# Two masked graph attention layers with residuals and layer normalisation

A Trainium2 kernel in raw Bass, and a series of changes to it. Each change is traced through the code, then its result is given.

The kernel keeps the adjacency matrix in `v` as signed fp8 values, 32 row tiles of 4096 columns, and works through each layer in chunks of up to eight row tiles. For every chunk, `vector` finds each row's maximum over its neighbours with `row_max` and builds diagonal matrices in `D`; the tensor engine then multiplies blocks of `v` by them into one of three rotating `zps` buffers. A step either has `vector` add the score terms after the product, or is seeded: `scalar` writes the score terms first and the product accumulates onto them. `scalar` takes the exponential into `Pm`, and the tensor engine accumulates sums and denominators in `acc`, which an epilogue on `gpsimd` or `vector` turns into normalised rows. Semaphores with counted waits order the engines against each other, and the list `users` fixes which `zps` buffer each step or side task takes.

## The inputs

The reference program's inputs, by name, type and shape:

~~~text
x: float32 [4096, 64]
adj: int32 [4096, 4096]
L0_gnn_entity_embs: float32 [4096, 64]
L0_gnn_W: float32 [64, 64]
L0_gnn_a: float32 [128, 1]
L1_gnn_weight_w: float32 [64, 64]
L1_gnn_weight_a: float32 [128, 1]
L1_gnn_bias: float32 [64]
~~~

## The kernel

This version passes the check below.

~~~python
from contextlib import ExitStack
import concourse.bass as bass
from concourse import mybir
F32 = mybir.dt.float32
BF16 = mybir.dt.bfloat16
FP8 = mybir.dt.float8e4
I8 = mybir.dt.int8
I32 = mybir.dt.int32
ALU = mybir.AluOpType
ACT = mybir.ActivationFunctionType
AX = mybir.AxisListType
P = 128
ALPHAS = (0.2, 0.01)
LN_EPS = 1e-5
PLUS_ONE_AS_INT8 = 56.0
MASK_MARGIN = 60.0
WIDTHS = ((4, 8, 8, 8, 4), (2, 6, 8, 8, 6, 2))
SEEDS = ((4, 8, 8, 4, 0), (26, 22, 18, 10, 0, 0))
def build(nc, x, adj, E, W0, a0, W1, a1, bias, out):
    N, F = x.shape
    F1 = F + 1
    G = 32
    JT = N // P
    chunks = [(l, sum(w[:c]), w[c]) for l, w in enumerate(WIDTHS) for c in range(len(w))]
    NCH = len(chunks)
    NC = len(WIDTHS[0])
    assert all(sum(w) == JT for w in WIDTHS)
    RT = max(max(w) for w in WIDTHS)
    CW = RT * P
    HALF = N // 2
    Q = 4
    QW = N // Q
    AHEAD = 2 * (WIDTHS[0][0] + 2)
    EARLY_J = 10
    LAG = 2
    SETUP_AT = 5
    GT = 4
    PB = 3
    ZB = 3
    BANK = 512
    FIRSTS = (0, NC)
    LASTS = (NC - 1, NCH - 1)
    u_scr = nc.dram_tensor("u_row_scratch", [N], BF16, kind="Internal").ap()
    s_scr = nc.dram_tensor("S_rows_scratch", [2, N], F32, kind="Internal").ap()
    with ExitStack() as ctx:
        def sb(name, shape, dt=F32):
            return ctx.enter_context(nc.sbuf_tensor(name, shape, dt))
        def sem(name):
            return ctx.enter_context(nc.semaphore(name))
        v = sb("v", [P, JT, N], FP8)
        v_bytes = v[:, :, :].bitcast(I8)
        adj_in = sb("adj_in", [P, 2, HALF], I32)
        u_row = sb("u_row", [P, N], BF16)
        S_row = sb("S_row", [P, 2, CW])
        Pm = sb("Pm", [P, PB, CW])
        VE = sb("VE", [P, JT, F])
        X = sb("X", [P, JT, F])
        junk = sb("junk", [P, 2, 5 * N // 16], I8)
        D = sb("D", [P, 2, RT, P], BF16)
        identf = sb("identf", [P, P])
        identb = sb("identb", [P, P], BF16)
        o = sb("o", [P, RT, F1])
        tAB = sb("tAB", [P, RT * (F1 + F)])
        tA = tAB[:, 0:RT * F1].rearrange("p (r f) -> p r f", f=F1)
        tB = tAB[:, RT * F1:].rearrange("p (r f) -> p r f", f=F)
        acc_sums = tAB[:, 0:CW // 2]
        acc_dens = tAB[:, CW // 2:CW // 2 + 2 * P]
        wbc = sb("wbc", [P, 4, F])
        bias_bc = sb("bias_bc", [P, F])
        W1d = sb("W1d", [P, P])
        pick = sb("pick", [P, 4])
        ones = sb("ones", [P, G])
        onesb = sb("onesb", [P, P], BF16)
        totW = sb("totW", [P, F1])
        t_col = sb("t_col", [P, JT])
        s_col = sb("s_col", [P, JT])
        S_col = sb("S_col", [P, JT])
        tau_col = sb("tau_col", [P, JT])
        ntau_col = sb("ntau_col", [P, JT])
        ebias = sb("ebias", [P, 2, JT])
        uS = sb("uS", [P, 2, JT])
        rowsU = sb("rowsU", [JT, P], BF16)
        rowsS = sb("rowsS", [JT, P])
        um = sb("um", [P, RT, Q])
        um8, T8, a8, A8, g8 = (sb(n, [P, RT]) for n in ("um8", "T8", "a8", "A8", "g8"))
        flag = sb("flag", [P, 2, RT])
        rden, tot1, mean, tot2, var, rstd, mhalf = (
            sb(n, [P, RT]) for n in ("rden", "tot1", "mean", "tot2", "var", "rstd", "mhalf"))
        ext = sb("ext", [P, 3])
        g3 = sb("g3", [P, 3])
        uoff = sb("uoff", [P, 2])
        tmin, halfR, Alo1, Alo2, Alo, K = (sb(n, [P, 1]) for n in ("tmin", "halfR", "Alo1", "Alo2", "Alo", "K"))
        tanh_bias = sb("tanh_bias", [P, 1])
        acol = sb("acol", [F, 4])
        prod = Pm[:, 0:2, :].rearrange("p a b -> p (a b)").rearrange("p (n f) -> p n f", f=F)
        xprod = S_row[:, :, :].rearrange("p a b -> p (a b)").rearrange("p (n f) -> p n f", f=F)
        arep = tB[0:F, :, :].rearrange("p a b -> p (a b)").rearrange("p (k m) -> p k m", m=P)
        wraw = o[0:F, 0:2, 0:F]
        wT = tA[0:F, 0:2, 0:F]
        wabs = tA[:, 2, 0:F]
        colsum = tA[:, 7, 0:F]
        totrep = tAB[0:F, 0:P]
        zps = ctx.enter_context(nc.psum_tensor("zps", [P, ZB, CW], F32))
        acc = ctx.enter_context(nc.psum_tensor("acc", [P, 2, BANK], F32))
        w_loaded, b_loaded, e_loaded, x_loaded = sem("w_loaded"), sem("b_loaded"), sem("e_loaded"), sem("x_loaded")
        adj_landed = [sem("adj_landed0"), sem("adj_landed1")]
        S_landed = [sem("S_landed0"), sem("S_landed1")]
        u_landed = [sem(f"u_landed{c}") for c in range(NC)]
        scr_written, out_written = sem("scr_written"), sem("out_written")
        memsets, ident_done, identb_done = sem("memsets"), sem("ident_done"), sem("identb_done")
        arep_done, wT_turned, wT_saved = sem("arep_done"), sem("wT_turned"), sem("wT_saved")
        wbc_done, wbc_saved, pick_done = sem("wbc_done"), sem("wbc_saved"), sem("pick_done")
        W1d_loaded = sem("W1d_loaded")
        S_first_written = sem("S_first_written")
        S_first_landed = [sem("S_first_landed0"), sem("S_first_landed1")]
        xprod_done, udiag_done, uspread_done, u_saved = (
            sem(n) for n in ("xprod_done", "udiag_done", "uspread_done", "u_saved"))
        ext_done, g3_done, ebias_done = sem("ext_done"), sem("g3_done"), sem("ebias_done")
        uS_ready, uS_turned, rows_saved = sem("uS_ready"), sem("uS_turned"), sem("rows_saved")
        colsum_done, tot_done, totrep_saved = sem("colsum_done"), sem("tot_done"), sem("totrep_saved")
        totW_done, totW_saved = sem("totW_done"), sem("totW_saved")
        tanh_done, max_done, D_ready = sem("tanh_done"), sem("max_done"), sem("D_ready")
        turned, z_done, exp_done, pv_done = sem("turned"), sem("z_done"), sem("exp_done"), sem("pv_done")
        seed_done = sem("seed_done")
        acc_saved, proj_done, o_saved = sem("acc_saved"), sem("proj_done"), sem("o_saved")
        flag_added, rden_done, min_done, elu_done = sem("flag_added"), sem("rden_done"), sem("min_done"), sem("elu_done")
        y_done, tot1_done, sq_done, tot2_done = sem("y_done"), sem("tot1_done"), sem("sq_done"), sem("tot2_done")
        rstd_done, new_done = sem("rstd_done"), sem("new_done")
        sprod_done, tprod_done = sem("sprod_done"), sem("tprod_done")
        dve_chain, pool_chain = sem("dve_chain"), sem("pool_chain")
        block = ctx.enter_context(nc.Block())
        def layer(C):
            return chunks[C][0]
        def R(C):
            return chunks[C][2]
        def xcols(C):
            return slice(chunks[C][1], chunks[C][1] + chunks[C][2])
        def rows(C):
            return slice(chunks[C][1] * P, (chunks[C][1] + chunks[C][2]) * P)
        def written(event):
            return 32 * min(event, NC - 1) + 16 * (event == NC)
        def early(q):
            n = chunks[NC - 1][1]
            if q == Q - 1:
                return slice(n * P, N)
            return slice(q * n // (Q - 1) * P, (q + 1) * n // (Q - 1) * P)
        def u_of(q):
            return [c for c in range(NC) if early(q).start < rows(c).stop and rows(c).start < early(q).stop]
        users = []
        for C in range(NCH):
            for J in range(JT):
                if C in FIRSTS:
                    users += [("totals", layer(C))] * (J == 2) + [("totals W", layer(C))] * (J == 5)
                else:
                    users += [("sums", C - 1)] * (J == 4) + [("rows", C - 1)] * (J == 22 and layer(C) == 0)
                users += [("step", JT * C + J)]
            if C in LASTS:
                users += [("sums", C)]
                if layer(C) == 0:
                    users += [("u", C), ("rows", C)]
        place = {user: n for n, user in enumerate(users)}
        def buf(what, number):
            return place[what, number] % ZB
        def wait_buf(eng, what, number):
            n = place[what, number]
            if n >= ZB:
                what, number = users[n - ZB]
                eng.wait_ge({"step": exp_done, "sums": o_saved, "rows": rows_saved, "totals": totrep_saved,
                             "totals W": totW_saved, "u": u_saved}[what],
                            {"rows": number + 2, "u": JT // GT + 1}.get(what, number + 1))
        seeded_steps = set()
        for C in range(NCH):
            may = [k for k in range(JT * C, JT * (C + 1)) if place["step", k] >= ZB
                   and users[place["step", k] - ZB][0] == "step" and users[place["step", k] - ZB][1] >= JT * C]
            n = SEEDS[layer(C)][C - FIRSTS[layer(C)]]
            seeded_steps |= {k for i, k in enumerate(may) if (i + 1) * n // len(may) > i * n // len(may)}
        def seeded(k):
            return k in seeded_steps
        def seeds(k):
            return sum(seeded(i) for i in range(k))
        def wait_S(eng, C):
            if C < 2:
                eng.wait_ge(S_first_landed[C], 16)
            else:
                eng.wait_ge(S_landed[C % 2], 16 * (C // 2))
        def group_tiles(C):
            return 2 if R(C) > 4 else 1
        def pieces_before(C):
            return Q * sum(R(c) for c in range(C))
        def u_bank(g):
            z = g // 2 % 2 if g < JT // GT else buf("u", NC - 1)
            return zps[:, z, g % 2 * BANK:(g % 2 + 1) * BANK]
        def udiag(g):
            return D[:, g // 2 % 2, g % 2 * GT:(g % 2 + 1) * GT, :]
        def stored(C):
            return 16 * (C - NC + 1)
        def halves_at(C, J):
            if C + 1 >= NC:
                return []
            first, end = max(AHEAD, 2 * chunks[C + 1][1]), 2 * (chunks[C + 1][1] + R(C + 1))
            return [h for h in range(first, end) if (h - first) * 27 // (end - first) == J]
        def pieces_at(C, J):
            if C + 1 == NC:
                n = (Q - 2) * R(NC)
                return [(i, i % R(NC), i // R(NC)) for i in range(n) if EARLY_J + i * (JT - EARLY_J) // n == J]
            if C + 1 == NCH:
                return []
            n = Q * R(C + 1)
            return [(i, i // Q, i % Q) for i in range(n) if i * 28 // n + 1 == J]
        def chain(eng, sem_, count):
            def link(ins):
                count[0] += 1
                ins.then_inc(sem_, 1)
                eng.wait_ge(sem_, count[0])
            return link
        @block.sync
        def _(sp):
            def load_half(H):
                if H >= 2:
                    sp.wait_ge(tanh_done, H - 1)
                sp.dma_start(adj_in[:, H % 2, :], adj[H // 2 * P:(H // 2 + 1) * P, H % 2 * HALF:(H % 2 + 1) * HALF])\
                    .then_inc(adj_landed[H % 2], 16)
            def load_S(C):
                if C >= 2:
                    sp.wait_ge(z_done, JT * (C - 1) - seeds(JT * (C - 1)))
                    sp.wait_ge(seed_done, seeds(JT * (C - 1)))
                sp.dma_start(S_row[:, C % 2, 0:R(C) * P], s_scr[layer(C):layer(C) + 1, rows(C)]
                             .broadcast_to([P, R(C) * P])).then_inc(S_landed[C % 2], 16)
            def store_rows(C):
                sp.wait_ge(rows_saved, C + 2)
                if C < NC - 1:
                    sp.dma_start(u_scr[rows(C)].rearrange("(n m) -> n m", m=P), rowsU[0:R(C), :])\
                        .then_inc(scr_written, 16)
                sp.dma_start(s_scr[1, rows(C)].rearrange("(n m) -> n m", m=P), rowsS[0:R(C), :])\
                    .then_inc(scr_written, 16)
            def load_u(C):
                sp.dma_start(u_row[:, rows(C)], u_scr[rows(C)].rearrange("(one n) -> one n", one=1)
                             .broadcast_to([P, R(C) * P])).then_inc(u_landed[C], 16)
            def store_out(C):
                sp.wait_ge(new_done, C + 1)
                sp.dma_start(out[rows(C), :].rearrange("(r p) f -> p r f", p=P), tB[:, 0:R(C), :])\
                    .then_inc(out_written, 16)
            sp.dma_start(wraw[:, 0, :], W0).then_inc(w_loaded, 16)
            for k in range(2):
                sp.dma_start(acol[:, k:k + 1], a0[k * F:(k + 1) * F, :]).then_inc(w_loaded, 16)
            sp.dma_start(VE[:, :, :], E.rearrange("(n p) f -> p n f", p=P)).then_inc(e_loaded, 16)
            for H in range(AHEAD):
                load_half(H)
            for C in range(NCH):
                for J in range(JT):
                    for H in halves_at(C, J):
                        load_half(H)
                if C == NC - 1:
                    sp.wait_ge(max_done, pieces_before(NC))
                    sp.wait_ge(scr_written, written(NC - 2))
                    for c in range(NC - 2):
                        load_u(c)
                    load_S(NC)
                    store_rows(NC - 2)
                    sp.wait_ge(scr_written, written(NC - 1))
                    load_u(NC - 2)
                    store_rows(NC - 1)
                    sp.wait_ge(scr_written, written(NC))
                    load_S(NC + 1)
                elif 1 <= C < NC:
                    store_rows(C - 1)
                    load_S(C + 1)
                elif NC < C < NCH - 1:
                    load_S(C + 1)
                if C > NC:
                    store_out(C - 1)
            store_out(NCH - 1)
            sp.wait_ge(out_written, stored(NCH - 1))
        def epilogue(eng, ns, link, C, sums=None, squares=None, inverse=None, scores=None):
            n = R(C)
            b3 = [P, n, F]
            xs = X[:, xcols(C), :]
            h, tAf, tBf = o[:, 0:n, 0:F], tA[:, 0:n, 0:F], tB[:, 0:n, :]
            def per_row(t):
                return t.unsqueeze(2).broadcast_to(b3)
            def per_feature(t):
                return t.unsqueeze(1).broadcast_to(b3)
            eng.wait_ge(totW_saved, layer(C) + 1)
            eng.wait_ge(proj_done, C + 1)
            eng.wait_ge(D_ready, C + 1)
            link(ns.tensor_tensor(tA[:, 0:n, :], flag[:, C % 2, 0:n].unsqueeze(2).broadcast_to([P, n, F1]),
                                  totW[:, :].unsqueeze(1).broadcast_to([P, n, F1]), ALU.mult))
            eng.wait_ge(o_saved, C + 1)
            ns.tensor_tensor(o[:, 0:n, :], o[:, 0:n, :], tA[:, 0:n, :], ALU.add).then_inc(flag_added, 1)
            if C in LASTS:
                reciprocal(C)
            eng.wait_ge(rden_done, C + 1)
            link(ns.tensor_tensor(h, h, per_row(rden[:, 0:n]), ALU.mult))
            if C == 0:
                eng.wait_ge(x_loaded, 16)
            link(ns.tensor_tensor(tBf, h, xs, ALU.add))
            if layer(C) == 0:
                ns.tensor_scalar(tAf, tBf, 0.0, -3.0e38, ALU.min, ALU.max).then_inc(min_done, 1)
                eng.wait_ge(min_done, C + 1)
                link(ns.tensor_tensor(tBf, tBf, tAf, ALU.subtract))
                link(ns.tensor_tensor(tBf, tBf, xs, ALU.add))
                eng.wait_ge(elu_done, C + 1)
                link(ns.tensor_scalar(h, h, 1.0, -1.0, ALU.mult, ALU.add))
                ns.tensor_tensor(tBf, tBf, h, ALU.add).then_inc(y_done, 1)
            else:
                if C == NC:
                    eng.wait_ge(b_loaded, 16)
                ns.tensor_tensor(tBf, tBf, per_feature(bias_bc[:, :]), ALU.add).then_inc(y_done, 1)
            if C in LASTS:
                sums(C)
            eng.wait_ge(tot1_done, C + 1)
            link(ns.tensor_scalar(mean[:, 0:n], tot1[:, 0:n], -1.0 / F, 0.0, ALU.mult, ALU.add))
            link(ns.tensor_tensor(tBf, tBf, per_row(mean[:, 0:n]), ALU.add))
            ns.tensor_tensor(tAf, tBf, tBf, ALU.mult).then_inc(sq_done, 1)
            (squares if C in LASTS else inverse)(C)
            eng.wait_ge(rstd_done, C + 1)
            ns.tensor_tensor(xs if layer(C) == 0 else tBf, tBf, per_row(rstd[:, 0:n]), ALU.mult).then_inc(new_done, 1)
            if layer(C) == 0:
                eng.wait_ge(new_done, C + 1)
                ns.tensor_tensor(tAf, xs, per_feature(wbc[:, 2, :]), ALU.mult).then_inc(sprod_done, 1)
                ns.tensor_tensor(tBf, xs, per_feature(wbc[:, 3, :]), ALU.mult).then_inc(tprod_done, 1)
                if C in LASTS:
                    scores(C)
        def reciprocal(C):
            nc.vector.wait_ge(flag_added, C + 1)
            nc.vector.reciprocal(rden[:, 0:R(C)], o[:, 0:R(C), F]).then_inc(rden_done, 1)
        @block.gpsimd
        def _(pool):
            link = chain(pool, pool_chain, [0])
            g = nc.gpsimd
            g.memset(identf[:, :], 0.0).then_inc(ident_done, 1)
            g.memset(W1d[:, :], 0.0).then_inc(memsets, 1)
            g.memset(totW[:, F:F1], float(N)).then_inc(memsets, 1)
            g.memset(ones[:, :], 1.0).then_inc(memsets, 1)
            g.memset(onesb[:, :], 1.0).then_inc(memsets, 1)
            g.memset(mhalf[:, :], -0.5).then_inc(memsets, 1)
            pool.wait_ge(ident_done, 1)
            g.affine_select(out=identf[:, :], in_=identf[:, :], compare_op=ALU.not_equal, fill=1.0,
                            base=0, pattern=[[-1, P]], channel_multiplier=1).then_inc(ident_done, 1)
            def inverse(C):
                pool.wait_ge(tot2_done, C + 1)
                link(g.tensor_scalar(var[:, 0:R(C)], tot2[:, 0:R(C)], 1.0 / F, LN_EPS, ALU.mult, ALU.add))
                g.tensor_tensor(rstd[:, 0:R(C)], var[:, 0:R(C)], mhalf[:, 0:R(C)], ALU.pow).then_inc(rstd_done, 1)
            def extremes(l):
                pool.wait_ge(ext_done, l + 1)
                g.partition_all_reduce(g3[:, :], ext[:, :], P, bass.bass_isa.ReduceOp.max).then_inc(g3_done, 1)
            pool.wait_ge(wbc_saved, 1)
            pool.wait_ge(x_loaded, 16)
            g.tensor_tensor(xprod, X[:, :, :], wbc[:, 0, :].unsqueeze(1).broadcast_to([P, JT, F]), ALU.mult)\
                .then_inc(xprod_done, 1)
            extremes(0)
            pool.wait_ge(rows_saved, 1)
            pool.dma_start(s_scr[0, :].rearrange("(n m) -> n m", m=P), rowsS[:, :]).then_inc(S_first_written, 16)
            pool.wait_ge(S_first_written, 16)
            for C in range(2):
                pool.dma_start(S_row[:, C, 0:R(C) * P], s_scr[0:1, rows(C)].broadcast_to([P, R(C) * P]))\
                    .then_inc(S_first_landed[C], 16)
            pool.wait_ge(memsets, 5)
            for C in range(NCH):
                if C in LASTS:
                    inverse(C)
                else:
                    epilogue(pool, g, link, C, inverse=inverse)
                if C == NC - 1:
                    extremes(1)
        @block.scalar
        def _(act):
            a = nc.scalar
            act.dma_start(wraw[:, 1, :], W1).then_inc(w_loaded, 16)
            for k in range(2):
                act.dma_start(acol[:, 2 + k:3 + k], a1[k * F:(k + 1) * F, :]).then_inc(w_loaded, 16)
            act.dma_start(X[:, :, :], x.rearrange("(n p) f -> p n f", p=P)).then_inc(x_loaded, 16)
            act.wait_ge(memsets, 1)
            for half in range(2):
                act.dma_start(W1d[half * F:(half + 1) * F, half * F:(half + 1) * F], W1).then_inc(W1d_loaded, 16)
            act.dma_start(bias_bc[:, :], bias.rearrange("(one f) -> one f", one=1).broadcast_to([P, F]))\
                .then_inc(b_loaded, 16)
            def convert(H):
                act.wait_ge(adj_landed[H % 2], 16 * (H // 2 + 1))
                a.activation(v[:, H // 2, H % 2 * HALF:(H % 2 + 1) * HALF], adj_in[:, H % 2, :], ACT.Tanh,
                             bias=tanh_bias[:, :], scale=40.0, saturate=False).then_inc(tanh_done, 1)
            def save_rows(C):
                act.wait_ge(uS_turned, C + 2)
                if C:
                    act.wait_ge(scr_written, written(C))
                else:
                    act.wait_ge(S_first_written, 16)
                if C < NC - 1:
                    a.activation(rowsU[0:R(C), :], zps[0:R(C), buf("rows", C), 0:P], ACT.Copy)
                a.activation(rowsS[0:R(C), :], zps[0:R(C), buf("rows", C), BANK:BANK + P], ACT.Copy)\
                    .then_inc(rows_saved, 1)
            def save_u(g, sl):
                act.wait_ge(uspread_done, g + 1)
                a.activation(u_row[:, sl], u_bank(g)[:, 0:sl.stop - sl.start], ACT.Copy).then_inc(u_saved, 1)
            def save_totals(l):
                act.wait_ge(tot_done, l + 1)
                a.activation(totrep, zps[0:F, buf("totals", l), 0:1].broadcast_to([F, P]), ACT.Copy)\
                    .then_inc(totrep_saved, 1)
            def save_totals_W(l):
                act.wait_ge(totW_done, l + 1)
                if l:
                    act.wait_ge(flag_added, NC)
                a.activation(totW[:, 0:F], zps[:, buf("totals W", l), 0:F], ACT.Copy)\
                    .then_inc(totW_saved, 1)
            def save_acc(C):
                act.wait_ge(pv_done, JT * (C + 1))
                if 1 <= C <= NC:
                    act.wait_ge(uS_ready, C + 1)
                if C > NC:
                    act.wait_ge(out_written, stored(C - 1))
                w, n = R(C) // 2 * P, group_tiles(C)
                a.activation(acc_sums[:, 0:w], acc[:, 0, 0:w], ACT.Copy)
                groups = R(C) // n * G
                a.activation(acc_dens[0:groups, 0:n * P], acc[0:groups, 1, 0:n * P], ACT.Copy)\
                    .then_inc(acc_saved, 1)
            def save_o(C):
                act.wait_ge(proj_done, C + 1)
                if C:
                    act.wait_ge(new_done, C)
                h, n = R(C) // 2, group_tiles(C)
                groups = R(C) // n
                z = zps[:, buf("sums", C), :]
                for s in range(2):
                    a.activation(o[:, s * h:(s + 1) * h, 0:F], z[:, 0:h * P]
                                 .rearrange("p (r s f) -> p s r f", s=2, f=F)[:, s], ACT.Copy)
                a.activation(o[:, 0:R(C), F].rearrange("p (q r) -> p r q", r=n),
                             z[:, BANK:BANK + 4 * n].rearrange("p (r q) -> p r q", q=4)[:, :, 0:groups],
                             ACT.Copy).then_inc(o_saved, 1)
            def elu_exp(C):
                act.wait_ge(min_done, C + 1)
                a.activation(o[:, 0:R(C), 0:F], tA[:, 0:R(C), 0:F], ACT.Exp).then_inc(elu_done, 1)
            act.wait_ge(identb_done, 1)
            for H in range(SETUP_AT):
                convert(H)
            for g in range(JT // GT):
                save_u(g, slice(g * GT * P, (g + 1) * GT * P))
            for H in range(SETUP_AT, AHEAD):
                convert(H)
            for C in range(NCH):
                act.wait_ge(ebias_done, 3 * (layer(C) + 1))
                wait_S(act, C)
                for J in range(JT):
                    k = JT * C + J
                    if C not in FIRSTS:
                        if J == 2:
                            save_acc(C - 1)
                        if J == 5:
                            save_o(C - 1)
                        if J == 10 and layer(C) == 0:
                            elu_exp(C - 1)
                        if J == 23 and layer(C) == 0:
                            save_rows(C - 1)
                    elif J == 3:
                        save_totals(layer(C))
                    elif J == 6:
                        save_totals_W(layer(C))
                    for H in halves_at(C, J):
                        convert(H)
                    if J + 1 < JT and seeded(k + 1):
                        wait_buf(act, "step", k + 1)
                        a.activation(zps[:, buf("step", k + 1), 0:R(C) * P], S_row[:, C % 2, 0:R(C) * P], ACT.Relu,
                                     bias=ntau_col[:, J + 1:J + 2]).then_inc(seed_done, 1)
                    if seeded(k):
                        act.wait_ge(turned, k + 1)
                    else:
                        act.wait_ge(z_done, k + 1 - seeds(k))
                    if k >= PB:
                        act.wait_ge(pv_done, k - PB + 1)
                    a.activation(Pm[:, k % PB, 0:R(C) * P], zps[:, buf("step", k), 0:R(C) * P], ACT.Exp,
                                 bias=ebias[:, int(seeded(k)), J:J + 1])\
                        .then_inc(exp_done, 1)
                if C in LASTS:
                    save_acc(C)
                    save_o(C)
                    if layer(C) == 0:
                        elu_exp(C)
                        act.wait_ge(max_done, pieces_before(NC))
                        save_u(JT // GT, rows(C))
                        save_rows(C)
        @block.vector
        def _(dve):
            link = chain(dve, dve_chain, [0])
            d = nc.vector
            d.memset(tanh_bias[:, :], -20.0).then_inc(identb_done, 1)
            dve.wait_ge(w_loaded, 96)
            for k in range(4):
                ins = d.tensor_copy(arep[:, k, :], acol[:, k:k + 1].broadcast_to([F, P]))
                ins.then_inc(arep_done, 1)
            dve.wait_ge(ident_done, 2)
            d.tensor_copy(identb[:, :], identf[:, :]).then_inc(identb_done, 1)
            for q in range(4):
                last = d.tensor_copy(pick[:, q:q + 1], identf[:, q * G:q * G + 1])
            last.then_inc(pick_done, 1)
            dve.wait_ge(wT_turned, 1)
            d.tensor_copy(wT, zps[0:F, 0:2, 0:F]).then_inc(wT_saved, 1)
            dve.wait_ge(wbc_done, 1)
            d.tensor_copy(wbc[:, :, :], zps[:, 1, BANK:BANK + 4 * F].rearrange("p (k f) -> p k f", f=F))\
                .then_inc(wbc_saved, 1)
            dve.wait_ge(wbc_saved, 1)
            dve.wait_ge(e_loaded, 16)
            link(d.tensor_tensor(prod, VE[:, :, :], wbc[:, 1, :].unsqueeze(1).broadcast_to([P, JT, F]), ALU.mult))
            link(d.tensor_reduce(t_col[:, :], prod, AX.X, ALU.add))
            dve.wait_ge(xprod_done, 1)
            link(d.tensor_reduce(s_col[:, :], xprod, AX.X, ALU.add))
            def scalars(l):
                al = ALPHAS[l]
                link(d.tensor_reduce(ext[:, 0:1], t_col[:, :], AX.X, ALU.max))
                link(d.tensor_reduce(ext[:, 1:2], t_col[:, :], AX.X, ALU.min))
                link(d.tensor_reduce(ext[:, 2:3], s_col[:, :], AX.X, ALU.min))
                d.tensor_scalar(ext[:, 1:3], ext[:, 1:3], -1.0, None, ALU.mult).then_inc(ext_done, 1)
                if l == 0:
                    d.tensor_scalar(uS[:, 1, :], s_col[:, :], -(1.0 - al), None, ALU.mult).then_inc(uS_ready, 1)
                link(d.tensor_scalar(S_col[:, :], s_col[:, :], -(1.0 - al), None, ALU.mult))
                link(d.tensor_scalar(tau_col[:, :], t_col[:, :], 1.0 - al, None, ALU.mult))
                dve.wait_ge(g3_done, l + 1)
                link(d.tensor_scalar(tmin[:, :], g3[:, 1:2], -1.0, None, ALU.mult))
                if l == 0:
                    link(d.tensor_scalar(uoff[:, 0:1], g3[:, 1:2], 1.0, None, ALU.add))
                link(d.tensor_tensor(halfR[:, :], g3[:, 0:1], g3[:, 1:2], ALU.add))
                link(d.tensor_scalar(halfR[:, :], halfR[:, :], 0.5, MASK_MARGIN, ALU.mult, ALU.add))
                link(d.tensor_scalar(Alo1[:, :], g3[:, 2:3], -(1.0 - al), None, ALU.mult))
                link(d.scalar_tensor_tensor(Alo2[:, :], g3[:, 0:1], -al, Alo1[:, :], ALU.mult, ALU.add))
                link(d.scalar_tensor_tensor(Alo[:, :], g3[:, 0:1], -1.0, Alo2[:, :], ALU.mult, ALU.min))
                link(d.tensor_tensor(K[:, :], Alo[:, :], halfR[:, :], ALU.subtract))
                if l:
                    dve.wait_ge(exp_done, JT * NC)
                d.tensor_scalar(ntau_col[:, :], t_col[:, :], al - 1.0, None, ALU.mult).then_inc(ebias_done, 1)
                d.tensor_scalar(ebias[:, 0, :], t_col[:, :], al, K[:, 0:1], ALU.mult, ALU.add).then_inc(ebias_done, 1)
                d.tensor_scalar(ebias[:, 1, :], t_col[:, :], K[:, 0:1], None, ALU.add).then_inc(ebias_done, 1)
            def column_totals(l):
                V = (VE, X)[l]
                d.tensor_reduce(colsum, V[:, :, :].rearrange("p n f -> p f n"), AX.X, ALU.add).then_inc(colsum_done, 1)
            def row_max(C, n, r, q):
                at = pieces_before(C) + n
                rt = chunks[C][1] + r
                cols = slice(q * QW, (q + 1) * QW)
                if layer(C) == 0:
                    dve.wait_ge(tanh_done, 2 * rt + q // 2 + 1)
                if C == 0:
                    dve.wait_ge(u_saved, (q + 1) * QW // (GT * P))
                if C == NC:
                    cols = early(q)
                    for c in u_of(q):
                        if c < NC - 1:
                            dve.wait_ge(u_landed[c], 16)
                        else:
                            dve.wait_ge(u_saved, JT // GT + 1)
                if at >= 2:
                    dve.wait_ge(max_done, at - 1)
                d.tensor_tensor_reduce(out=junk[:, at % 2, 0:cols.stop - cols.start],
                                       in0=v_bytes[:, rt, cols], in1=u_row[:, cols], scale=1.0, scalar=-3.0e38,
                                       op0=ALU.mult, op1=ALU.max, accum_out=um[:, r, q:q + 1]).then_inc(max_done, 1)
            def diagonals(C):
                l, xc = layer(C), xcols(C)
                al = ALPHAS[l]
                n = R(C)
                um8_, T_, a_, A_, g_ = (b[:, 0:n] for b in (um8, T8, a8, A8, g8))
                dve.wait_ge(max_done, pieces_before(C + 1))
                link(d.tensor_reduce(um8_, um[:, 0:n, :], AX.X, ALU.max))
                link(d.tensor_scalar(T_, um8_, 1.0 / PLUS_ONE_AS_INT8, uoff[:, l:l + 1], ALU.mult, ALU.subtract))
                link(d.tensor_scalar(T_, T_, tmin[:, 0:1], None, ALU.max))
                link(d.scalar_tensor_tensor(a_, T_, -al, S_col[:, xc], ALU.mult, ALU.subtract))
                link(d.scalar_tensor_tensor(A_, T_, -1.0, a_, ALU.mult, ALU.min))
                link(d.tensor_scalar(g_, A_, K[:, 0:1], None, ALU.subtract))
                if C >= 2:
                    dve.wait_ge(flag_added, C - 1)
                    dve.wait_ge(turned, JT * (C - 1))
                link(d.tensor_scalar(flag[:, C % 2, 0:n], um8_, 0.0, 1.0, ALU.is_lt, ALU.mult))
                for r in range(n):
                    last = d.tensor_scalar(D[:, C % 2, r, :], identb[:, :], g8[:, r:r + 1], None, ALU.mult)
                last.then_inc(D_ready, 1)
            def spread_u(g, u, n):
                if g >= GT:
                    dve.wait_ge(uspread_done, g - GT + 1)
                d.tensor_tensor(udiag(g)[:, 0:n, :], identb[:, :].unsqueeze(1).broadcast_to([P, n, P]),
                                u.unsqueeze(2).broadcast_to([P, n, P]), ALU.mult).then_inc(udiag_done, 1)
            def sums(C):
                dve.wait_ge(y_done, C + 1)
                d.tensor_reduce(tot1[:, 0:R(C)], tB[:, 0:R(C), :], AX.X, ALU.add).then_inc(tot1_done, 1)
            def squares(C):
                dve.wait_ge(sq_done, C + 1)
                d.tensor_reduce(tot2[:, 0:R(C)], tA[:, 0:R(C), 0:F], AX.X, ALU.add).then_inc(tot2_done, 1)
            def scores(C):
                xc = xcols(C)
                dve.wait_ge(sprod_done, C + 1)
                link(d.tensor_reduce(s_col[:, xc], tA[:, 0:R(C), 0:F], AX.X, ALU.add))
                dve.wait_ge(tprod_done, C + 1)
                link(d.tensor_reduce(t_col[:, xc], tB[:, 0:R(C), :], AX.X, ALU.add))
                dve.wait_ge(uS_turned, C + 1)
                d.tensor_scalar(uS[:, 0, 0:R(C)], t_col[:, xc], uoff[:, 1:2], None, ALU.add)
                d.tensor_scalar(uS[:, 1, 0:R(C)], s_col[:, xc], -(1.0 - ALPHAS[1]), None, ALU.mult)\
                    .then_inc(uS_ready, 1)
            scalars(0)
            link(d.tensor_scalar(uS[:, 0, :], t_col[:, :], uoff[:, 0:1], None, ALU.add))
            for g in range(JT // GT):
                spread_u(g, uS[:, 0, g * GT:(g + 1) * GT], GT)
            dve.wait_ge(uS_turned, 1)
            d.tensor_copy(rowsS[:, :], acc[0:JT, 1, 0:P]).then_inc(rows_saved, 1)
            link(d.scalar_tensor_tensor(wabs, wbc[:, 3, :], -1.0, wbc[:, 3, :], ALU.mult, ALU.max))
            link(d.tensor_reduce(uoff[:, 1:2], wabs, AX.X, ALU.add))
            link(d.tensor_scalar(uoff[:, 1:2], uoff[:, 1:2], float(F) ** 0.5, 1.0, ALU.mult, ALU.add))
            for n in range(Q * R(0)):
                row_max(0, n, n // Q, n % Q)
            diagonals(0)
            for C in range(NCH):
                wait_S(dve, C)
                nxt = C + 1
                for J in range(JT):
                    k = JT * C + J
                    if C not in FIRSTS:
                        if J == 7:
                            reciprocal(C - 1)
                        if J == 13:
                            sums(C - 1)
                        if J == 17:
                            squares(C - 1)
                        if J == 21 and layer(C) == 0:
                            scores(C - 1)
                    if not seeded(k):
                        dve.wait_ge(turned, k + 1)
                        z = zps[:, buf("step", k), 0:R(C) * P]
                        d.scalar_tensor_tensor(z, S_row[:, C % 2, 0:R(C) * P], tau_col[:, J:J + 1], z,
                                               ALU.max, ALU.add).then_inc(z_done, 1)
                    if J == 1 and C in FIRSTS:
                        column_totals(layer(C))
                    for n, r, q in pieces_at(C, J):
                        row_max(nxt, n, r, q)
                    if J == JT - 2 and nxt < NCH and nxt != NC:
                        diagonals(nxt)
                if C == NC - 1:
                    for n in range((Q - 2) * R(NC), (Q - 1) * R(NC)):
                        row_max(NC, n, n % R(NC), n // R(NC))
                    epilogue(dve, d, link, C, sums, squares, None, scores)
                    dve.wait_ge(uS_ready, NC + 1)
                    spread_u(JT // GT, uS[:, 0, 0:R(C)], R(C))
                    scalars(1)
                    for n in range((Q - 1) * R(NC), Q * R(NC)):
                        row_max(NC, n, n % R(NC), n // R(NC))
                    diagonals(NC)
                if C == NCH - 1:
                    epilogue(dve, d, link, C, sums, squares)
        @block.tensor
        def _(pe):
            t = nc.tensor
            pe.wait_ge(w_loaded, 96)
            pe.wait_ge(ident_done, 2)
            for l in range(2):
                last = t.transpose(zps[0:F, l, 0:F], wraw[:, l, :], identf[0:F, 0:F])
            last.then_inc(wT_turned, 1)
            pe.wait_ge(arep_done, 4)
            pe.wait_ge(wT_saved, 1)
            for k in range(4):
                last = t.matmul(zps[:, 1, BANK + k * F:BANK + (k + 1) * F], arep[:, k, :], wT[:, k // 2, :],
                                start=True, stop=True)
            last.then_inc(wbc_done, 1)
            def turn_rows(C):
                pe.wait_ge(uS_ready, C + 2)
                wait_buf(pe, "rows", C)
                z, n = buf("rows", C), R(C)
                if C < NC - 1:
                    t.transpose(zps[0:n, z, 0:P], uS[:, 0, 0:n], identf[:, :])
                t.transpose(zps[0:n, z, BANK:BANK + P], uS[:, 1, 0:n], identf[:, :]).then_inc(uS_turned, 1)
            def spread_u(g, n):
                pe.wait_ge(udiag_done, g + 1)
                if g == JT // GT:
                    wait_buf(pe, "u", NC - 1)
                elif g >= GT:
                    pe.wait_ge(u_saved, g - GT + 1)
                t.matmul(u_bank(g)[:, 0:n * P], onesb[:, :], udiag(g)[:, 0:n, :].rearrange("p n m -> p (n m)"),
                         start=True, stop=True).then_inc(uspread_done, 1)
            def totals(l):
                pe.wait_ge(colsum_done, l + 1)
                wait_buf(pe, "totals", l)
                t.matmul(zps[0:F, buf("totals", l), 0:1], colsum, ones[:, 0:1], start=True, stop=True)\
                    .then_inc(tot_done, 1)
            def totals_W(l):
                pe.wait_ge(totrep_saved, l + 1)
                wait_buf(pe, "totals W", l)
                t.matmul(zps[:, buf("totals W", l), 0:F], totrep, (identf, W1d)[l][0:F, 0:F],
                         start=True, stop=True).then_inc(totW_done, 1)
            def project(C):
                pe.wait_ge(acc_saved, C + 1)
                wait_buf(pe, "sums", C)
                z = buf("sums", C)
                for r in range(R(C) // 2):
                    t.matmul(zps[:, z, r * P:(r + 1) * P], acc_sums[:, r * P:(r + 1) * P],
                             (identf, W1d)[layer(C)][:, :], start=True, stop=True)
                n, groups = group_tiles(C), R(C) // group_tiles(C)
                for r in range(n):
                    last = t.matmul(zps[:, z, BANK + r * 4:BANK + r * 4 + groups],
                                    acc_dens[0:groups * G, r * P:(r + 1) * P], pick[0:groups * G, 0:groups],
                                    start=True, stop=True)
                last.then_inc(proj_done, 1)
            def product(k):
                C, J = k // JT, k % JT
                if J == 0:
                    if C == 0:
                        pe.wait_ge(rows_saved, 1)
                    else:
                        pe.wait_ge(acc_saved, C)
                pe.wait_ge(exp_done, k + 1)
                V, w = (VE, X)[layer(C)], R(C) // 2 * P
                first, end = J == 0, J == JT - 1
                for s in range(2):
                    t.matmul(acc[s * F:(s + 1) * F, 0, 0:w], V[:, J, :], Pm[:, k % PB, s * w:(s + 1) * w],
                             start=first, stop=end)
                w = group_tiles(C) * P
                for q in range(R(C) * P // w):
                    last = t.matmul(acc[q * G:(q + 1) * G, 1, 0:w], ones[:, :],
                                    Pm[:, k % PB, q * w:(q + 1) * w], start=first, stop=end)
                last.then_inc(pv_done, 1)
            pe.wait_ge(uS_ready, 1)
            t.transpose(acc[0:JT, 1, 0:P], uS[:, 1, 0:JT], identf[:, :]).then_inc(uS_turned, 1)
            pe.wait_ge(memsets, 5)
            pe.wait_ge(pick_done, 1)
            pe.wait_ge(W1d_loaded, 32)
            pe.wait_ge(wbc_saved, 1)
            for g in range(JT // GT):
                spread_u(g, GT)
            pe.wait_ge(u_saved, JT // GT)
            for C in range(NCH):
                pe.wait_ge(D_ready, C + 1)
                for J in range(JT):
                    k = JT * C + J
                    if C not in FIRSTS:
                        if J == 4:
                            project(C - 1)
                        if J == 22 and layer(C) == 0:
                            turn_rows(C - 1)
                    elif J == 2:
                        totals(layer(C))
                    elif J == 5:
                        totals_W(layer(C))
                    if seeded(k):
                        pe.wait_ge(seed_done, seeds(k) + 1)
                    else:
                        wait_buf(pe, "step", k)
                    for r in range(R(C)):
                        last = t.matmul(zps[:, buf("step", k), r * P:(r + 1) * P],
                                        v[:, chunks[C][1] + r, J * P:(J + 1) * P], D[:, C % 2, r, :],
                                        start=(r * P % BANK == 0 and not seeded(k)), stop=True,
                                        skip_group_check=True)
                    last.then_inc(turned, 1)
                    if k - LAG >= JT * FIRSTS[layer(C)]:
                        product(k - LAG)
                if C in LASTS:
                    for k in range(JT * (C + 1) - LAG, JT * (C + 1)):
                        product(k)
                    project(C)
                    if layer(C) == 0:
                        spread_u(JT // GT, R(C))
                        turn_rows(C)
_INS = ["x", "adj", "L0_gnn_entity_embs", "L0_gnn_W", "L0_gnn_a", "L1_gnn_weight_w", "L1_gnn_weight_a", "L1_gnn_bias"]
def kernel(**inputs):
    import numpy as _np
    import concourse.bacc as _bacc
    from concourse.bass_utils import run_bass_kernel_spmd as _run
    nc = _bacc.Bacc("TRN2", target_bir_lowering=False, num_devices=1)
    arrays, args = {}, []
    for name in _INS:
        a = _np.ascontiguousarray(inputs[name])
        arrays[f"in_{name}"] = a
        args.append(nc.dram_tensor(f"in_{name}", a.shape, mybir.dt.from_np(a.dtype), kind="ExternalInput").ap())
    out = nc.dram_tensor("out", inputs["x"].shape, F32, kind="ExternalOutput").ap()
    build(nc, *args, out)
    r = _run(nc, [arrays], core_ids=[0])
    return r.results[0]["out"]
~~~

## The check

Each version is built for the chip and then run in the instruction-level simulator with its race detector on. The run must end, and the outputs must be finite and agree with the reference within bounds. A version can fail by a data race (a PSUM bank conflict among them), a semaphore race, a deadlock, NaN or inf, wrong values, a read of memory that it has not written, or a refusal by the build. The simulator fills memory that was never written with NaN and refuses most reads of bytes that still belong to an earlier tile.

## Change 1, to the kernel above

~~~diff
--- before.py
+++ after.py
@@ -12,10 +12,10 @@
 P = 128
 ALPHAS = (0.2, 0.01)
 LN_EPS = 1e-5
-PLUS_ONE_AS_INT8 = 56.0
+ONE_AS_INT8, HALF_AS_INT8 = 56.0, 48.0
 MASK_MARGIN = 60.0
 WIDTHS = ((4, 8, 8, 8, 4), (2, 6, 8, 8, 6, 2))
-SEEDS = ((4, 8, 8, 4, 0), (26, 22, 18, 10, 0, 0))
+SEEDS = ((20, 26, 26, 12, 0), (26, 22, 18, 10, 0, 0))
 def build(nc, x, adj, E, W0, a0, W1, a1, bias, out):
     N, F = x.shape
     F1 = F + 1
@@ -30,6 +30,7 @@
     HALF = N // 2
     Q = 4
     QW = N // Q
+    BY_ACT = WIDTHS[0][0] + WIDTHS[0][1]
     AHEAD = 2 * (WIDTHS[0][0] + 2)
     EARLY_J = 10
     LAG = 2
@@ -86,6 +87,8 @@
         flag = sb("flag", [P, 2, RT])
         rden, tot1, mean, tot2, var, rstd, mhalf = (
             sb(n, [P, RT]) for n in ("rden", "tot1", "mean", "tot2", "var", "rstd", "mhalf"))
+        u_unit = sb("u_unit", [P, JT])
+        g_unit = sb("g_unit", [P, JT])
         ext = sb("ext", [P, 3])
         g3 = sb("g3", [P, 3])
         uoff = sb("uoff", [P, 2])
@@ -119,7 +122,7 @@
         uS_ready, uS_turned, rows_saved = sem("uS_ready"), sem("uS_turned"), sem("rows_saved")
         colsum_done, tot_done, totrep_saved = sem("colsum_done"), sem("tot_done"), sem("totrep_saved")
         totW_done, totW_saved = sem("totW_done"), sem("totW_saved")
-        tanh_done, max_done, D_ready = sem("tanh_done"), sem("max_done"), sem("D_ready")
+        tanh_done, compared, max_done, D_ready = sem("tanh_done"), sem("compared"), sem("max_done"), sem("D_ready")
         turned, z_done, exp_done, pv_done = sem("turned"), sem("z_done"), sem("exp_done"), sem("pv_done")
         seed_done = sem("seed_done")
         acc_saved, proj_done, o_saved = sem("acc_saved"), sem("proj_done"), sem("o_saved")
@@ -178,6 +181,11 @@
             return k in seeded_steps
         def seeds(k):
             return sum(seeded(i) for i in range(k))
+        def wait_v(eng, H):
+            if H < 2 * BY_ACT:
+                eng.wait_ge(tanh_done, H + 1)
+            else:
+                eng.wait_ge(compared, H + 1 - 2 * BY_ACT)
         def wait_S(eng, C):
             if C < 2:
                 eng.wait_ge(S_first_landed[C], 16)
@@ -217,7 +225,7 @@
         def _(sp):
             def load_half(H):
                 if H >= 2:
-                    sp.wait_ge(tanh_done, H - 1)
+                    wait_v(sp, H - 2)
                 sp.dma_start(adj_in[:, H % 2, :], adj[H // 2 * P:(H // 2 + 1) * P, H % 2 * HALF:(H % 2 + 1) * HALF])\
                     .then_inc(adj_landed[H % 2], 16)
             def load_S(C):
@@ -333,6 +341,9 @@
             g.memset(totW[:, F:F1], float(N)).then_inc(memsets, 1)
             g.memset(ones[:, :], 1.0).then_inc(memsets, 1)
             g.memset(onesb[:, :], 1.0).then_inc(memsets, 1)
+            for tiles, byte, value in ((slice(0, BY_ACT), ONE_AS_INT8, 1.0), (slice(BY_ACT, JT), HALF_AS_INT8, 0.5)):
+                g.memset(u_unit[:, tiles], 1.0 / byte).then_inc(memsets, 1)
+                g.memset(g_unit[:, tiles], 1.0 / value).then_inc(memsets, 1)
             g.memset(mhalf[:, :], -0.5).then_inc(memsets, 1)
             pool.wait_ge(ident_done, 1)
             g.affine_select(out=identf[:, :], in_=identf[:, :], compare_op=ALU.not_equal, fill=1.0,
@@ -530,12 +541,16 @@
             def column_totals(l):
                 V = (VE, X)[l]
                 d.tensor_reduce(colsum, V[:, :, :].rearrange("p n f -> p f n"), AX.X, ALU.add).then_inc(colsum_done, 1)
+            def compare(H):
+                dve.wait_ge(adj_landed[H % 2], 16 * (H // 2 + 1))
+                d.tensor_scalar(v[:, H // 2, H % 2 * HALF:(H % 2 + 1) * HALF], adj_in[:, H % 2, :], 0.0, 0.5,
+                                ALU.is_gt, ALU.subtract, saturate=False).then_inc(compared, 1)
             def row_max(C, n, r, q):
                 at = pieces_before(C) + n
                 rt = chunks[C][1] + r
                 cols = slice(q * QW, (q + 1) * QW)
                 if layer(C) == 0:
-                    dve.wait_ge(tanh_done, 2 * rt + q // 2 + 1)
+                    wait_v(dve, 2 * rt + q // 2)
                 if C == 0:
                     dve.wait_ge(u_saved, (q + 1) * QW // (GT * P))
                 if C == NC:
@@ -557,11 +572,11 @@
                 um8_, T_, a_, A_, g_ = (b[:, 0:n] for b in (um8, T8, a8, A8, g8))
                 dve.wait_ge(max_done, pieces_before(C + 1))
                 link(d.tensor_reduce(um8_, um[:, 0:n, :], AX.X, ALU.max))
-                link(d.tensor_scalar(T_, um8_, 1.0 / PLUS_ONE_AS_INT8, uoff[:, l:l + 1], ALU.mult, ALU.subtract))
-                link(d.tensor_scalar(T_, T_, tmin[:, 0:1], None, ALU.max))
+                link(d.tensor_tensor(T_, um8_, u_unit[:, xc], ALU.mult))
+                link(d.tensor_scalar(T_, T_, uoff[:, l:l + 1], tmin[:, 0:1], ALU.subtract, ALU.max))
                 link(d.scalar_tensor_tensor(a_, T_, -al, S_col[:, xc], ALU.mult, ALU.subtract))
                 link(d.scalar_tensor_tensor(A_, T_, -1.0, a_, ALU.mult, ALU.min))
-                link(d.tensor_scalar(g_, A_, K[:, 0:1], None, ALU.subtract))
+                link(d.scalar_tensor_tensor(g_, A_, K[:, 0:1], g_unit[:, xc], ALU.subtract, ALU.mult))
                 if C >= 2:
                     dve.wait_ge(flag_added, C - 1)
                     dve.wait_ge(turned, JT * (C - 1))
@@ -599,6 +614,7 @@
             link(d.scalar_tensor_tensor(wabs, wbc[:, 3, :], -1.0, wbc[:, 3, :], ALU.mult, ALU.max))
             link(d.tensor_reduce(uoff[:, 1:2], wabs, AX.X, ALU.add))
             link(d.tensor_scalar(uoff[:, 1:2], uoff[:, 1:2], float(F) ** 0.5, 1.0, ALU.mult, ALU.add))
+            dve.wait_ge(memsets, 9)
             for n in range(Q * R(0)):
                 row_max(0, n, n // Q, n % Q)
             diagonals(0)
@@ -623,6 +639,9 @@
                                                ALU.max, ALU.add).then_inc(z_done, 1)
                     if J == 1 and C in FIRSTS:
                         column_totals(layer(C))
+                    for H in halves_at(C, J):
+                        if H >= 2 * BY_ACT:
+                            compare(H)
                     for n, r, q in pieces_at(C, J):
                         row_max(nxt, n, r, q)
                     if J == JT - 2 and nxt < NCH and nxt != NC:
~~~

The change adds a `vector` comparison that writes `v` as plus or minus 0.5 for tiles from `BY_ACT` on, scales those rows by `u_unit` and `g_unit`, and raises the layer-0 `SEEDS`. Two things are to be checked: whether `u_unit` and `g_unit` match the encoding held in each tile of `v`, and whether each half of `v` has one writer, whose semaphore `wait_v` names.

`compare` computes `(adj > 0) - 0.5`, and +0.5 has the byte `HALF_AS_INT8`, 48. `BY_ACT` is 4 + 8 = 12, so the memsets give tiles 12 to 31 a `u_unit` of 1/48 and a `g_unit` of 2, and tiles 0 to 11 the values 1/56 and 1 for the plus or minus 1 of `convert`. The scales match the writer that `wait_v` assigns to each tile.

`halves_at(1, 0)` lists half 24. `scalar` calls `convert(24)` with no bound on H; `vector` passes `if H >= 2 * BY_ACT:` and calls `compare(24)`. Both wait for the 13th landing on `adj_landed[0]` and write the same 2048 columns of `v`. Step 32 is unseeded, so `vector` has first waited for `turned` 33, which the tensor engine reached after step 31's seed and `exp_done` 30. On `scalar`, the exponentials of steps 30 and 31 and then `convert(24)` come after that seed. The two writes are unordered.

A second fault follows: `load_half(26)` waits on `compared`, leaving `convert(24)`'s read of `adj_in` unprotected. It needs `compare(24)` first.

Verdict: it fails with a data race.

Result: the version failed with a data race.

~~~text
RaceCondition: Single-core race (core 0)
WRITE(v) without proper synchronization with prior op WRITE(v) which is Activation instruction #94, but this WRITE is only synchronized with Activation instructions through #91.
Prior Instruction I-773 : ACT Activation wait:S[adj_landed0]>=208 out=[dt.float8e4@v_set+49152:[[131072, 128], [1, 2048]]] in=[dt.int32@adj_in_set:[[4096, 128], [1, 2048]], dt.float32@tanh_bias_set:[[1, 128], [1, 1]], 40, 0] func=ActivationFunctionType.Tanh  update:S[tanh_done]++1
[cut]
~~~

## Change 2, to the kernel above

~~~diff
--- before.py
+++ after.py
@@ -12,10 +12,10 @@
 P = 128
 ALPHAS = (0.2, 0.01)
 LN_EPS = 1e-5
-PLUS_ONE_AS_INT8 = 56.0
+ONE_AS_INT8, HALF_AS_INT8 = 56.0, 48.0
 MASK_MARGIN = 60.0
 WIDTHS = ((4, 8, 8, 8, 4), (2, 6, 8, 8, 6, 2))
-SEEDS = ((4, 8, 8, 4, 0), (26, 22, 18, 10, 0, 0))
+SEEDS = ((20, 26, 26, 12, 0), (26, 22, 18, 10, 0, 0))
 def build(nc, x, adj, E, W0, a0, W1, a1, bias, out):
     N, F = x.shape
     F1 = F + 1
@@ -30,6 +30,7 @@
     HALF = N // 2
     Q = 4
     QW = N // Q
+    BY_ACT = WIDTHS[0][0] + WIDTHS[0][1]
     AHEAD = 2 * (WIDTHS[0][0] + 2)
     EARLY_J = 10
     LAG = 2
@@ -86,6 +87,8 @@
         flag = sb("flag", [P, 2, RT])
         rden, tot1, mean, tot2, var, rstd, mhalf = (
             sb(n, [P, RT]) for n in ("rden", "tot1", "mean", "tot2", "var", "rstd", "mhalf"))
+        u_unit = sb("u_unit", [P, JT])
+        g_unit = sb("g_unit", [P, JT])
         ext = sb("ext", [P, 3])
         g3 = sb("g3", [P, 3])
         uoff = sb("uoff", [P, 2])
@@ -119,7 +122,7 @@
         uS_ready, uS_turned, rows_saved = sem("uS_ready"), sem("uS_turned"), sem("rows_saved")
         colsum_done, tot_done, totrep_saved = sem("colsum_done"), sem("tot_done"), sem("totrep_saved")
         totW_done, totW_saved = sem("totW_done"), sem("totW_saved")
-        tanh_done, max_done, D_ready = sem("tanh_done"), sem("max_done"), sem("D_ready")
+        tanh_done, compared, max_done, D_ready = sem("tanh_done"), sem("compared"), sem("max_done"), sem("D_ready")
         turned, z_done, exp_done, pv_done = sem("turned"), sem("z_done"), sem("exp_done"), sem("pv_done")
         seed_done = sem("seed_done")
         acc_saved, proj_done, o_saved = sem("acc_saved"), sem("proj_done"), sem("o_saved")
@@ -178,6 +181,11 @@
             return k in seeded_steps
         def seeds(k):
             return sum(seeded(i) for i in range(k))
+        def wait_v(eng, H):
+            if H < 2 * BY_ACT:
+                eng.wait_ge(tanh_done, H + 1)
+            else:
+                eng.wait_ge(compared, H + 1 - 2 * BY_ACT)
         def wait_S(eng, C):
             if C < 2:
                 eng.wait_ge(S_first_landed[C], 16)
@@ -217,7 +225,7 @@
         def _(sp):
             def load_half(H):
                 if H >= 2:
-                    sp.wait_ge(tanh_done, H - 1)
+                    wait_v(sp, H - 2)
                 sp.dma_start(adj_in[:, H % 2, :], adj[H // 2 * P:(H // 2 + 1) * P, H % 2 * HALF:(H % 2 + 1) * HALF])\
                     .then_inc(adj_landed[H % 2], 16)
             def load_S(C):
@@ -333,6 +341,9 @@
             g.memset(totW[:, F:F1], float(N)).then_inc(memsets, 1)
             g.memset(ones[:, :], 1.0).then_inc(memsets, 1)
             g.memset(onesb[:, :], 1.0).then_inc(memsets, 1)
+            for tiles, byte, value in ((slice(0, BY_ACT), ONE_AS_INT8, 1.0), (slice(BY_ACT, JT), HALF_AS_INT8, 0.5)):
+                g.memset(u_unit[:, tiles], 1.0 / byte).then_inc(memsets, 1)
+                g.memset(g_unit[:, tiles], 1.0 / value).then_inc(memsets, 1)
             g.memset(mhalf[:, :], -0.5).then_inc(memsets, 1)
             pool.wait_ge(ident_done, 1)
             g.affine_select(out=identf[:, :], in_=identf[:, :], compare_op=ALU.not_equal, fill=1.0,
@@ -455,7 +466,8 @@
                     elif J == 6:
                         save_totals_W(layer(C))
                     for H in halves_at(C, J):
-                        convert(H)
+                        if H < 2 * BY_ACT:
+                            convert(H)
                     if J + 1 < JT and seeded(k + 1):
                         wait_buf(act, "step", k + 1)
                         a.activation(zps[:, buf("step", k + 1), 0:R(C) * P], S_row[:, C % 2, 0:R(C) * P], ACT.Relu,
@@ -530,12 +542,16 @@
             def column_totals(l):
                 V = (VE, X)[l]
                 d.tensor_reduce(colsum, V[:, :, :].rearrange("p n f -> p f n"), AX.X, ALU.add).then_inc(colsum_done, 1)
+            def compare(H):
+                dve.wait_ge(adj_landed[H % 2], 16 * (H // 2 + 1))
+                d.tensor_scalar(v[:, H // 2, H % 2 * HALF:(H % 2 + 1) * HALF], adj_in[:, H % 2, :], 0.0, 0.5,
+                                ALU.is_gt, ALU.subtract, saturate=False).then_inc(compared, 1)
             def row_max(C, n, r, q):
                 at = pieces_before(C) + n
                 rt = chunks[C][1] + r
                 cols = slice(q * QW, (q + 1) * QW)
                 if layer(C) == 0:
-                    dve.wait_ge(tanh_done, 2 * rt + q // 2 + 1)
+                    wait_v(dve, 2 * rt + q // 2)
                 if C == 0:
                     dve.wait_ge(u_saved, (q + 1) * QW // (GT * P))
                 if C == NC:
@@ -557,11 +573,11 @@
                 um8_, T_, a_, A_, g_ = (b[:, 0:n] for b in (um8, T8, a8, A8, g8))
                 dve.wait_ge(max_done, pieces_before(C + 1))
                 link(d.tensor_reduce(um8_, um[:, 0:n, :], AX.X, ALU.max))
-                link(d.tensor_scalar(T_, um8_, 1.0 / PLUS_ONE_AS_INT8, uoff[:, l:l + 1], ALU.mult, ALU.subtract))
-                link(d.tensor_scalar(T_, T_, tmin[:, 0:1], None, ALU.max))
+                link(d.tensor_tensor(T_, um8_, u_unit[:, xc], ALU.mult))
+                link(d.tensor_scalar(T_, T_, uoff[:, l:l + 1], tmin[:, 0:1], ALU.subtract, ALU.max))
                 link(d.scalar_tensor_tensor(a_, T_, -al, S_col[:, xc], ALU.mult, ALU.subtract))
                 link(d.scalar_tensor_tensor(A_, T_, -1.0, a_, ALU.mult, ALU.min))
-                link(d.tensor_scalar(g_, A_, K[:, 0:1], None, ALU.subtract))
+                link(d.scalar_tensor_tensor(g_, A_, K[:, 0:1], g_unit[:, xc], ALU.subtract, ALU.mult))
                 if C >= 2:
                     dve.wait_ge(flag_added, C - 1)
                     dve.wait_ge(turned, JT * (C - 1))
@@ -599,6 +615,7 @@
             link(d.scalar_tensor_tensor(wabs, wbc[:, 3, :], -1.0, wbc[:, 3, :], ALU.mult, ALU.max))
             link(d.tensor_reduce(uoff[:, 1:2], wabs, AX.X, ALU.add))
             link(d.tensor_scalar(uoff[:, 1:2], uoff[:, 1:2], float(F) ** 0.5, 1.0, ALU.mult, ALU.add))
+            dve.wait_ge(memsets, 9)
             for n in range(Q * R(0)):
                 row_max(0, n, n // Q, n % Q)
             diagonals(0)
@@ -623,6 +640,9 @@
                                                ALU.max, ALU.add).then_inc(z_done, 1)
                     if J == 1 and C in FIRSTS:
                         column_totals(layer(C))
+                    for H in halves_at(C, J):
+                        if H >= 2 * BY_ACT:
+                            compare(H)
                     for n, r, q in pieces_at(C, J):
                         row_max(nxt, n, r, q)
                     if J == JT - 2 and nxt < NCH and nxt != NC:
~~~

The change splits the adjacency conversion between `convert` on `scalar` and a new `compare` on `vector` writing plus or minus 0.5, adds per-tile scales, and raises the layer-0 `SEEDS`. Two things are to be checked: whether `wait_v` orders every reuse of `adj_in` and read of `v` after the right engine's write, and whether each seeded step accumulates onto its seed across all columns of its `zps` buffer.

`convert` writes halves 0 to 23 and `compare` halves 24 to 63, each ascending, so `tanh_done` reaches H + 1 after half H and `compared` reaches H - 23. `load_half(H)` reuses its slot after `wait_v(sp, H - 2)`: load 25 waits for `tanh_done` 24, load 26 for `compared` 1. `row_max` names its own half. In chunk 1 `compare(24 + m)` is issued at step `m * 27 // 16`, ahead of that half's first piece at `2m * 28 // 32 + 1`. The tensor engine reads a chunk's tiles after `D_ready`, which follows all its pieces. Every reuse and read follows the writer.

`may` admits step k only if the buffer's previous user is a step of the same chunk, which wrote the same `R(C) * P` columns. The Trainium skill's page "PSUM — Partial Sum Buffer" says matmul writes set the bits and ScalarE writes leave them alone. With `start` false the product adds onto the seed in every column. `scalar` seeds after the previous user's exponential, and the tensor engine waits for `seed_done` at `seeds(k) + 1`.

Verdict: it passes the check.

Result: the version passed the check.

## Change 3, on top of change 2

~~~diff
--- before.py
+++ after.py
@@ -33,6 +33,8 @@
     BY_ACT = WIDTHS[0][0] + WIDTHS[0][1]
     AHEAD = 2 * (WIDTHS[0][0] + 2)
     EARLY_J = 10
+    MAX_STEPS = 28
+    LEAD = 3
     LAG = 2
     SETUP_AT = 5
     GT = 4
@@ -214,7 +216,16 @@
             if C + 1 == NCH:
                 return []
             n = Q * R(C + 1)
-            return [(i, i // Q, i % Q) for i in range(n) if i * 28 // n + 1 == J]
+            return [(i, i // Q, i % Q) for i in range(n) if i * MAX_STEPS // n == J]
+        convert_at = {}
+        for C in range(NC - 1):
+            for J in range(JT):
+                for _, r, q in pieces_at(C, J):
+                    H = 2 * (chunks[C + 1][1] + r) + q // 2
+                    if q % 2 == 0 and H >= AHEAD:
+                        convert_at.setdefault(max(0, JT * C + J - LEAD), []).append(H)
+        def halves_at(C, J):
+            return convert_at.get(JT * C + J, [])
         def chain(eng, sem_, count):
             def link(ins):
                 count[0] += 1
@@ -645,7 +656,7 @@
                             compare(H)
                     for n, r, q in pieces_at(C, J):
                         row_max(nxt, n, r, q)
-                    if J == JT - 2 and nxt < NCH and nxt != NC:
+                    if J == MAX_STEPS and nxt < NCH and nxt != NC:
                         diagonals(nxt)
                 if C == NC - 1:
                     for n in range((Q - 2) * R(NC), (Q - 1) * R(NC)):
~~~

The change derives `halves_at` from `pieces_at`, placing each conversion `LEAD` steps before its first use, and spreads the `row_max` pieces over steps 0 to `MAX_STEPS` - 1, with `diagonals` at `MAX_STEPS`. Two things are to be checked: whether `convert_at` lists each half from `AHEAD` on once, in ascending order, and whether loads moved into the preceding chunk leave no circular wait among `sync`, `scalar` and `vector`.

`pieces_at` places piece i = 4r + q at `i * MAX_STEPS // n`, and the loop keeps q = 0 and q = 2, one entry per half, with i rising. Half 12 falls at step 7 - 3 = 4 and half 23 at 26 - 3 = 23. Halves 24 and 25 fall at steps 29 and 30, 40 and 41 at 61 and 62, 56 at 93 and 57 at 96. Keys never fall, so halves 12 to 63 appear once, ascending, and the counts in `wait_v` hold.

In chunk 0, `load_half(25)` needs `convert(23)` from step 23, ahead of `compare(24)` at step 29. In chunk 1 `sync` ends with loads 40 and 41, which need `compared` 15 and 16, from steps 53 and 55. Only then come `store_rows(0)` and `load_S(2)`, first needed in chunk 2. Load 56 needs `compared` 31, from step 85; `store_rows(1)` and `load_S(3)` behind it are first needed in chunk 3. Each wait points to an earlier step. The last piece is at J = 27, before `diagonals` at 28.

Verdict: it passes the check.

Result: the version passed the check.

## Change 4, on top of change 3

~~~diff
--- before.py
+++ after.py
@@ -33,7 +33,7 @@
     BY_ACT = WIDTHS[0][0] + WIDTHS[0][1]
     AHEAD = 2 * (WIDTHS[0][0] + 2)
     EARLY_J = 10
-    MAX_STEPS = 28
+    MAX_STEPS = 30
     LEAD = 3
     LAG = 2
     SETUP_AT = 5
@@ -204,11 +204,6 @@
             return D[:, g // 2 % 2, g % 2 * GT:(g % 2 + 1) * GT, :]
         def stored(C):
             return 16 * (C - NC + 1)
-        def halves_at(C, J):
-            if C + 1 >= NC:
-                return []
-            first, end = max(AHEAD, 2 * chunks[C + 1][1]), 2 * (chunks[C + 1][1] + R(C + 1))
-            return [h for h in range(first, end) if (h - first) * 27 // (end - first) == J]
         def pieces_at(C, J):
             if C + 1 == NC:
                 n = (Q - 2) * R(NC)
~~~

The change raises `MAX_STEPS` from 28 to 30 and deletes the earlier of the two definitions of `halves_at`. Two things are to be checked: whether every `row_max` piece of a chunk is issued before its `diagonals` call at `J == MAX_STEPS`, and whether every use of `halves_at` resolves to the `convert_at` version, with each half converted before its piece.

Outside chunks 0 and 5, a chunk of width w has n = 4w pieces, and piece i goes to step `i * MAX_STEPS // n`. With 30, the last piece lands at 31 * 30 // 32 = 29 for width 8, at 28 for widths 6 and 4, and at 26 for width 2. `diagonals(nxt)` runs at J = 30, which exists because `JT` is 32, and waits for `max_done` at `pieces_before(C + 1)`. All its pieces precede it on `vector`.

The version it starts from binds `halves_at` twice in `build`, and the second binding reads `convert_at`; deleting the first leaves the calls in `sync`, `scalar` and `vector` on that one. Each half from 12 on sits three steps before its first piece: half 23 at 28 - 3 = 25, half 24 at 29, half 39 at 57, half 63 at 119. `row_max` still waits through `wait_v`. Loads 40 and 41, at steps 61 and 62, need `compared` 15 and 16, from steps 55 and 57. Load 56, at step 93, needs `compared` 31, from step 87. Each wait is met by an earlier step.

Verdict: it passes the check.

Result: the version passed the check.

## Change 5, on top of change 2

~~~diff
--- before.py
+++ after.py
@@ -14,8 +14,8 @@
 LN_EPS = 1e-5
 ONE_AS_INT8, HALF_AS_INT8 = 56.0, 48.0
 MASK_MARGIN = 60.0
-WIDTHS = ((4, 8, 8, 8, 4), (2, 6, 8, 8, 6, 2))
-SEEDS = ((20, 26, 26, 12, 0), (26, 22, 18, 10, 0, 0))
+WIDTHS = ((4, 8, 8, 8, 4), (4, 8, 8, 8, 4))
+SEEDS = ((20, 26, 26, 12, 0), (26, 22, 18, 10, 0))
 def build(nc, x, adj, E, W0, a0, W1, a1, bias, out):
     N, F = x.shape
     F1 = F + 1
@@ -466,8 +466,7 @@
                     elif J == 6:
                         save_totals_W(layer(C))
                     for H in halves_at(C, J):
-                        if H < 2 * BY_ACT:
-                            convert(H)
+                        convert(H)
                     if J + 1 < JT and seeded(k + 1):
                         wait_buf(act, "step", k + 1)
                         a.activation(zps[:, buf("step", k + 1), 0:R(C) * P], S_row[:, C % 2, 0:R(C) * P], ACT.Relu,
~~~

The change gives layer 1 the five chunk widths of layer 0, shortens its `SEEDS` to match, and has `scalar` call `convert` for every half that `halves_at` lists. Two things are to be checked: whether the schedule built from `chunks`, `LASTS` and `pieces_at` stays consistent with ten chunks, and whether each half of `v` is written by one engine, the one `wait_v` waits for.

Both rows of `WIDTHS` sum to 32, so the assert holds; `chunks` has ten entries, `NC` is 5 and `LASTS` is (4, 9). `SEEDS[1]` has five entries for C - 5 = 0 to 4. For chunk 5, `pieces_at(4, J)` issues 2 * 4 = 8 pieces at J = 10, 12, 15, 18, 21, 23, 26 and 29. The two loops after chunk 4 issue four each, which makes the 16 that `pieces_before(6)` adds. The ten-chunk schedule is consistent.

`2 * BY_ACT` is 24, and `halves_at(1, 0)` lists half 24. `vector` calls `compare(24)` for it and `scalar` now calls `convert(24)`, both writing one 2048-column half of `v` after the same landing on `adj_landed[0]`. Step 32 is unseeded, so `vector` waits for `turned` 33 first; behind that the tensor engine has seen step 31's seed and `exp_done` 30. `scalar` issues exponentials 30 and 31 and then `convert(24)` after that seed, so nothing in this chain covers its write. `wait_v` names `compared` for this half, which `convert` never raises: the two writes race.

Verdict: it fails with a data race.

Result: the version failed with a data race.

~~~text
RaceCondition: Single-core race (core 0)
WRITE(v) without proper synchronization with prior op WRITE(v) which is Activation instruction #94, but this WRITE is only synchronized with Activation instructions through #91.
Prior Instruction I-743 : ACT Activation wait:S[adj_landed0]>=208 out=[dt.float8e4@v_set+49152:[[131072, 128], [1, 2048]]] in=[dt.int32@adj_in_set:[[4096, 128], [1, 2048]], dt.float32@tanh_bias_set:[[1, 128], [1, 1]], 40, 0] func=ActivationFunctionType.Tanh  update:S[tanh_done]++1
[cut]
~~~
